# A change to a kernel

A Trainium2 kernel in raw Bass. Each change is traced through the code before it is run; then its result is given, and at the end why.

## The inputs

From the reference program:

~~~python
kernel_name = 'mk_adj_resnorm_d2_adj_r2_d3a5c9'
_drawn_inputs = setup_inputs
def setup_inputs(seed: int=0):
    np.random.seed(seed)
    _w = jnp.asarray
    def _rec_inputs():
        import jax
        import jax.numpy as jnp
        _gk = jax.random.key(seed)
        x = -0.0002928 + 1 * jax.random.normal(jax.random.fold_in(_gk, 1), (2048, 256), jnp.float32)
        _a = jax.random.bernoulli(jax.random.fold_in(_gk, 2), 0.000976562, (2048, 2048))
        adj = _a
        return (x, adj)
    x, adj = _rec_inputs()
    def _L0_gnn_setup():
        import jax, jax.numpy as jnp
        import numpy as np
        N = 4096
        D = 256
        NEG = -1e+30
        key = jax.random.key(seed)
        ks = jax.random.split(key, 5)
        neuron_states = jax.random.normal(ks[0], (N, D), dtype=jnp.float32)
        adjacency = jax.random.bernoulli(ks[1], 0.05, (N, N))
        Wq = jax.random.normal(ks[2], (D, D), dtype=jnp.float32) / np.sqrt(D)
        Wk = jax.random.normal(ks[3], (D, D), dtype=jnp.float32) / np.sqrt(D)
        Wv = jax.random.normal(ks[4], (D, D), dtype=jnp.float32) / np.sqrt(D)
        return {'neuron_states': neuron_states, 'adjacency': adjacency, 'Wq': Wq, 'Wk': Wk, 'Wv': Wv}
    _L0_gnn_all = _L0_gnn_setup()
    _L0_gnn_in = {k: v for k, v in _L0_gnn_all.items() if k in ('Wq', 'Wk', 'Wv')}
    del _L0_gnn_all
    def _L1_gnn_setup():
        import jax, jax.numpy as jnp
        import numpy as np
        N = 4096
        D = 256
        NEG = -1e+30
        key = jax.random.key(seed)
        ks = jax.random.split(key, 5)
        neuron_states = jax.random.normal(ks[0], (N, D), dtype=jnp.float32)
        adjacency = jax.random.bernoulli(ks[1], 0.05, (N, N))
        Wq = jax.random.normal(ks[2], (D, D), dtype=jnp.float32) / np.sqrt(D)
        Wk = jax.random.normal(ks[3], (D, D), dtype=jnp.float32) / np.sqrt(D)
        Wv = jax.random.normal(ks[4], (D, D), dtype=jnp.float32) / np.sqrt(D)
        return {'neuron_states': neuron_states, 'adjacency': adjacency, 'Wq': Wq, 'Wk': Wk, 'Wv': Wv}
    _L1_gnn_all = _L1_gnn_setup()
    _L1_gnn_in = {k: v for k, v in _L1_gnn_all.items() if k in ('Wq', 'Wk', 'Wv')}
    del _L1_gnn_all
    return {'x': x, 'adj': adj, 'L0_gnn_Wq': _L0_gnn_in['Wq'], 'L0_gnn_Wk': _L0_gnn_in['Wk'], 'L0_gnn_Wv': _L0_gnn_in['Wv'], 'L1_gnn_Wq': _L1_gnn_in['Wq'], 'L1_gnn_Wk': _L1_gnn_in['Wk'], 'L1_gnn_Wv': _L1_gnn_in['Wv']}
def setup_inputs(seed=0):
    import zlib
    import numpy as np
    out = dict(_drawn_inputs(seed))
    spreads = {}
    factors = {}
    for name, (base, spread) in spreads.items():
        noise = np.random.default_rng([zlib.crc32(name.encode()), seed]).standard_normal(out[name].shape)
        drawn = base * np.exp(spread * noise) if base else spread * noise
        out[name] = jnp.asarray(drawn.astype(out[name].dtype))
    for name, factor in factors.items():
        out[name] = (out[name] * factor).astype(out[name].dtype)
    return out
~~~

## The kernel

This version passes the check below. Parts that the changes do not touch are left out, as marked.

~~~python
import concourse.bass as bass
from concourse import mybir
from contextlib import ExitStack
F32 = mybir.dt.float32
BF16 = mybir.dt.bfloat16
F16 = mybir.dt.float16
FP8 = mybir.dt.float8e4
U32 = mybir.dt.uint32
I32 = mybir.dt.int32
ALU = mybir.AluOpType
ACT = mybir.ActivationFunctionType
AX = mybir.AxisListType.X
P = 128
N = 2048
D = 256
T = N // P
H = D // P
LAYERS = 2
EPS = 1e-5
BANK = 512
TRUE_AS_FP8 = 2.0 ** -9
NO_EDGE = -(2.0 ** 100)
G = 16
NW = N // G
WT = P // G
QUARTERS = 4
QT = T // QUARTERS
HALVES = 2
HT = T // HALVES
S = 2
KG = 8
KW = S * KG
KO = 8
SLOTS = S + KO
NOBODY = -NO_EDGE / 2
CODES = 2 * KW - S
CODE0 = 127 + 7
LR = KO + 1
PAIRS = T // 2
SETUP = 4
LIST_AT = (0, 64)
CONSTS = 14
LONG = 512
FIRST_PAIRS = 3
FIRST_ROWS = 2 * P * FIRST_PAIRS
AHEAD = 12
EARLY_PAIRS = 2
SHORT = 192
def edges_and_dense(nc, x, adj, wq, wk, wv, out):
    ctx = ExitStack()
    with ctx:
        def sb(name, shape, dt=F32):
            return ctx.enter_context(nc.sbuf_tensor(name, shape, dt))
        def sem(name):
            return ctx.enter_context(nc.semaphore(name))
        x1_dram = nc.dram_tensor("x1_rows", (N, D), F32, kind="Internal").ap()
        X0 = sb("X0", [P, T, D])
        X1 = sb("X1", [P, T, D])
        X = [X0, X1, X0]
        adj_words = sb("adj_words", [P, T, N // 4], U32)
        W = sb("W", [P, LAYERS, 3, H, D])
        M = sb("M", [P, LAYERS, H, D])
        WvT = sb("WvT", [P, LAYERS, H, D])
        ident = sb("ident", [P, P])
        ones = sb("ones", [P, P])
        before = sb("before", [P, P], F16)
# ... lines 67 to 70 left out
        edge = sb("edge", [P, 1])
        iota_w = sb("iota_w", [1, QT, NW], BF16)
        one_h = sb("one_h", [1, P], BF16)
        row = sb("row", [P, 1], I32)
        row_lo = sb("row_lo", [P, 1], I32)
        row_exp = sb("row_exp", [P, 1], I32)
        row_pow = sb("row_pow", [P, 1], I32)
        group = sb("group", [P, WT])
        pack = sb("pack", [P, WT], BF16)
        top = sb("top", [P, T, KW])
        d_u, d_w, d_e = (sb(n, [P, HT, S], U32) for n in "d_u d_w d_e".split())
# ... lines 82 to 89 left out
        shift = sb("shift", [P, T])
        count = sb("count", [P, HALVES])
        per_query = sb("per_query", [P, T, LR], F16)
        own = sb("own", [P, T, P])
# ... lines 94 to 105 left out
        Q = sb("Q", [P, T, D])
# ... lines 107 to 111 left out
        def lent(first, width, dt=F32):
            home = list_room if dt == F32 else list_room.bitcast(dt)
            return home[:, first * HT:(first + width) * HT].rearrange("p (t k) -> p t k", t=HT)
        present = lent(0, CODES)
        codes = lent(CODES, CODES)
        word_u, word_w, first_e, second_e = (lent(2 * CODES + i * KW, KW, U32) for i in range(4))
        first_p, rest, second_p, code1, code2 = (lent(2 * CODES + i * KW, KW) for i in range(4, 9))
        prod = sb("prod", [P, 2 * (S + 1), D])
        dist = sb("dist", [P, HT, P])
# ... lines 121 to 144 left out
        one_qT = row_room[:, 4 * D:5 * D].rearrange("p (h n) -> p h n", h=H)
        bn = row_room[:, 5 * D:5 * D + 6 * T].rearrange("p (t k) -> p t k", t=T)
        mean2, gap, m2, mean, gap2, m2e, var_eps, std, rstd = (
            row_room[:, 5 * D + (6 + i) * T:5 * D + (7 + i) * T] for i in range(9))
        no_edge_ident = sb("no_edge_ident", [P, P], BF16)
        bn_row = sb("bn_row", [P, 6])
        row_top, row_neg_top, row_has, row_total, row_inv, row_scale = (
            sb(n, [P, 1]) for n in "row_top row_neg_top row_has row_total row_inv row_scale".split())
        PS = ctx.enter_context(nc.psum_tensor("PS", [P, 8, BANK], F32))
        names = """w_first w_in x_first_in x_in x_rest_in memsets consts dc packed chained directs counted off_ps off_read shifts
            dist_ready own_ready own_copied own_t_ps own_t_sb l_ps listed over_ready flag m_ps m_sb xt_ps xt_sb q_ps q_sb
            rested qe_ready e_done s_done sk_in sk_ready masked topped me_ready totalled first_in both_in p_ready a_ready
            y_ready y_sb_ready o_ready res stats spread logged rooted scaled normed normed_last x1_first x1_stored stored""".split()
        s = {n: sem(n) for n in names}
        names = """x_again no_edge_set no_edge staged xt_ps xt_sb q_ps q_sb slab scored topped neg_topped has exped
            t_ps t_act t_dve y_ps y_sb o_ps res stat moved inved scaled ln var_ready std_ready rstd_ready kept
            normed stored""".split()
        sa = {n: sem("all_" + n) for n in names}
        a_in = [sem(f"a_in{c}") for c in range(QUARTERS)]
        pause = sb("pause", [P, BANK], BF16)
        d_in = [[sem(f"d_in{t}_{k}") for k in range(S)] for t in range(T)]
        o_in = [sem(f"o_in{t}") for t in range(T)]
        block = ctx.enter_context(nc.Block())
        def too_many(eng):
            eng.wait_ge(s["flag"], 1)
            return eng.If(eng.value_load(over_i[0:1, 0:1], min_val=0, max_val=P))
        def need(eng, name, value):
            if not isinstance(value, int) or value > 0:
                eng.wait_ge(s[name] if isinstance(name, str) else name, value)
        def tile(ap, t):
            return ap[:, bass.ds(t, 1), :].rearrange("p a d -> p (a d)")
        def halves(bank):
            return PS[:, bank, :].rearrange("p (j d) -> p j d", j=2)
        def words(t, g):
            w0, w1 = ((0, FIRST_ROWS // G), (FIRST_ROWS // G, NW))[g]
            return PS[:, t // QT, t % QT * NW + w0:t % QT * NW + w1]
        def grouped(ap):
            return ap.rearrange("p t (g k) -> p t g k", g=S)
        def among(k):
            return 0 <= k < PAIRS
        def expanded(n, j):
            return PS[:, n % 2, j * D:j * D + D]
        def edge_tops(n, p):
            return PS[:, (n + last_pair(p)) % 2, 0:2]
        def summed_at(j):
            return PS[:, 4, j * D:j * D + D]
        def list_bank(h):
            return 5 - 3 * h
        def own_t_bank(c):
            return (1, 3, 6, 7)[c]
        def parts(p):
            return ((0, 1), (1, 2)) if last_pair(p) else ((0, 2),)
        def last_pair(k):
            return k == PAIRS - 1
        def projected_into(j):
            return PS[:, 5 - 2 * j, 0:D]
        QUERIES_IN = ({1: 4, 2: 5, 4: 6, 5: 7}, {0: 11, 1: 12, 2: 13, 4: 14, 5: 15})
        LATE = range(PAIRS, PAIRS + 3)
        def queries_into(z):
            return 5 if z in LATE and z % 2 == 1 else 7
        def products_done(n, j):
            if n < PAIRS or n >= PAIRS + EARLY_PAIRS:
                return 2 * S * n + S * (j + 1)
            return 2 * S * PAIRS + 2 * EARLY_PAIRS + 2 * (n - PAIRS) + j + 1
        def roots_done(n, j=1):
            return n + n // PAIRS + 1 + (1 if last_pair(n % PAIRS) and j == 1 else 0)
        def offsets_done(n):
            return (PAIRS - 2) * (n // PAIRS) + min(n % PAIRS + 1, PAIRS - 2)
        def norms_done(layer, k):
            return (T - 4) * layer + 2 * (k + 1)
        def last_norms_done(layer, t):
            return 4 * layer + t - (T - 4) + 1
        @block.sync
        def _(sp):
            def adjacency(c):
                at_q = c * QT * P // 4
                sp.dma_start(adj_words[:, :, at_q:at_q + QT * P // 4],
                             adj[:, at_q:at_q + QT * P // 4].rearrange("(t p) n -> p t n", p=P)).then_inc(a_in[c], 16)
            def rows_in(t0, t1, name):
                sp.dma_start(X0[:, t0:t1, :], x[P * t0:P * t1, :].rearrange("(t p) d -> p t d", p=P)).then_inc(s[name], 16)
            adjacency(0)
            adjacency(1)
            for i, w in enumerate((wq[0], wk[0])):
                sp.dma_start(W[:, 0, i, :, :], w.rearrange("(h p) d -> p h d", p=P)).then_inc(s["w_first"], 16)
            rows_in(0, QT, "x_first_in")
            adjacency(2)
            adjacency(3)
            rows_in(QT, HT, "x_in")
            for n, i, w in ((0, 2, wv[0]), (1, 0, wq[1]), (1, 1, wk[1]), (1, 2, wv[1])):
                sp.dma_start(W[:, n, i, :, :], w.rearrange("(h p) d -> p h d", p=P)).then_inc(s["w_in"], 16)
            rows_in(HT, T, "x_rest_in")
            for layer, rows, name in ((0, x1_dram, "x1_stored"), (1, out, "stored")):
                for k in range(PAIRS - 1):
                    if k < PAIRS - 2:
                        sp.wait_ge(s["normed"], norms_done(layer, k))
                    else:
                        sp.wait_ge(s["normed_last"], last_norms_done(layer, 2 * k + 1))
                    sp.dma_start(rows[2 * P * k:2 * P * (k + 1), :].rearrange("(t p) d -> p t d", p=P),
                                 X[layer + 1][:, 2 * k:2 * k + 2, :]).then_inc(
                                     s["x1_first" if layer == 0 and k < FIRST_PAIRS else name], 16)
                for t in (T - 2, T - 1):
                    sp.wait_ge(s["normed_last"], last_norms_done(layer, t))
                    sp.dma_start(rows[P * t:P * (t + 1), :], X[layer + 1][:, t, :]).then_inc(s[name], 16)
            sp.wait_ge(s["stored"], 16 * (PAIRS + 1))
            with too_many(sp):
                sp.dma_start(X0[:, :, :], x.rearrange("(t p) d -> p t d", p=P)).then_inc(sa["x_again"], 16)
                sp.wait_ge(sa["normed"], LAYERS * T)
                sp.dma_start(out.rearrange("(t p) d -> p t d", p=P), X[LAYERS][:, :, :]).then_inc(sa["stored"], 16)
                sp.wait_ge(sa["stored"], 16)
        @block.gpsimd
        def _(pool):
# ... lines 256 to 261 left out
            pool.affine_select(out=group[:, :], in_=group[:, :], compare_op=ALU.is_ge, fill=0.0, base=0,
                               pattern=[[-G, WT]], channel_multiplier=1).then_inc(s["memsets"], 1)
            pool.wait_ge(s["memsets"], 5)
            pool.affine_select(out=group[:, :], in_=group[:, :], compare_op=ALU.is_ge, fill=0.0, base=G - 1,
                               pattern=[[G, WT]], channel_multiplier=-1).then_inc(s["consts"], 1)
            pool.iota(iota_w[:, :, :], pattern=[[0, QT], [1, NW]], base=0, channel_multiplier=0,
                      allow_small_or_imprecise_dtypes=True).then_inc(s["consts"], 1)
            pool.memset(one_h[:, :], 1.0).then_inc(s["consts"], 1)
            pool.affine_select(out=ident[:, :], in_=ident[:, :], compare_op=ALU.not_equal, fill=1.0, base=0,
# ... lines 271 to 279 left out
            pool.iota(iota_q[:, :], pattern=[[1, P]], base=0, channel_multiplier=0,
                      allow_small_or_imprecise_dtypes=True).then_inc(s["consts"], 1)
            pool.iota(iota_k[:, :], pattern=[[1, KO]], base=0, channel_multiplier=0,
                      allow_small_or_imprecise_dtypes=True).then_inc(s["consts"], 1)
            pool.iota(edge[:, :], pattern=[[0, 1]], base=0, channel_multiplier=1,
                      allow_small_or_imprecise_dtypes=True).then_inc(s["consts"], 1)
            rests = {"n": 0}
            def rest(width):
                need(pool, "rested", rests["n"])
                pool.memset(pause[:, 0:width], 0.0).then_inc(s["rested"], 1)
                rests["n"] += 1
            def direct_row(rows, t, k):
                pool.indirect_dma_start(xd[:, t, k, :], None, rows,
                                        bass.IndirectOffsetOnAxis(ap=d_row[:, t, k:k + 1], axis=0)).then_inc(d_in[t][k], 16)
            def overflow_row(rows, t):
                pool.indirect_dma_start(xo[:, t, :], None, rows,
                                        bass.IndirectOffsetOnAxis(ap=e_row[:, t:t + 1], axis=0)).then_inc(o_in[t], 16)
            def direct(rows, t, width=SHORT):
                for k in range(S):
                    direct_row(rows, t, k)
                    rest(width)
            def overflow(rows, t):
                overflow_row(rows, t)
                rest(SHORT)
            pool.wait_ge(s["directs"], 1)
            for t in range(3):
                direct(x, t, LONG)
            direct(x, 3)
            pool.wait_ge(s["directs"], 2)
            direct(x, 4)
            direct(x, 5)
            pool.wait_ge(s["listed"], 1)
            for t in range(6):
                overflow(x, t)
            for t in (6, 7):
                direct(x, t)
                overflow(x, t)
            pool.wait_ge(s["directs"], QUARTERS)
            for t in (HT, HT + 1):
                direct(x, t)
            pool.wait_ge(s["listed"], 2)
            for t in (HT, HT + 1):
                overflow(x, t)
            for t in range(HT + 2, T):
                overflow(x, t)
                direct(x, t)
            pool.wait_ge(s["x1_first"], 16 * FIRST_PAIRS)
            for t in range(AHEAD):
                pool.wait_ge(s["first_in"], 2 * (t // 2 + 1))
                direct_row(x1_dram[0:FIRST_ROWS, :], t, 0)
                rest(SHORT)
            pool.wait_ge(s["x1_stored"], 16 * (PAIRS + 1 - FIRST_PAIRS))
            for k in range(PAIRS):
                for t in (2 * k, 2 * k + 1):
                    overflow_row(x1_dram, t)
                    if k > 0:
                        rest(SHORT)
                for t in (2 * k, 2 * k + 1):
                    direct_row(x1_dram, t, 1)
                    if k > 0:
                        rest(SHORT)
                    if t >= AHEAD:
                        direct_row(x1_dram, t, 0)
                        rest(SHORT)
            with too_many(pool):
                pool.memset(no_edge_ident[:, :], 0.0).then_inc(sa["no_edge_set"], 1)
                pool.wait_ge(sa["no_edge_set"], 1)
                pool.affine_select(out=no_edge_ident[:, :], in_=no_edge_ident[:, :], compare_op=ALU.not_equal,
                                   fill=NO_EDGE / TRUE_AS_FP8, base=0, pattern=[[-1, P]],
                                   channel_multiplier=1).then_inc(sa["no_edge"], 1)
                for layer in range(LAYERS):
                    if layer == 0:
                        pool.wait_ge(sa["x_again"], 16)
                    else:
                        pool.wait_ge(sa["normed"], layer * T)
                    with pool.Fori(0, T) as t:
                        pool.wait_ge(sa["xt_ps"], t + (layer * T + 1))
                        pool.tensor_copy(one_row[:, :], tile(X[layer], t)).then_inc(sa["staged"], 1)
                    with pool.Fori(0, T) as t:
                        pool.wait_ge(sa["res"], t + (layer * T + 2))
                        pool.tensor_copy(tile(X[layer + 1], t), new_row[:, :]).then_inc(sa["kept"], 1)
        @block.scalar
        def _(act):
            def weights(n, bank, into, nth):
                act.wait_ge(s["m_ps"], nth)
                act.activation(into[:, n, :, :], PS[:, bank, :].rearrange("p (h d) -> p h d", h=H), ACT.Copy).then_inc(s["m_sb"], 1)
            act.preload_act_table_set("natural_log_exp_and_others")
            def rows_turned(z):
                act.wait_ge(s["xt_ps"], z + 1)
                act.activation(xt[:, z % 2, :, :, :], PS[:, 6, :].rearrange("p (j h n) -> p j h n", j=2, h=H),
                               ACT.Copy).then_inc(s["xt_sb"], 1)
            def queries(z):
                k = z % PAIRS
                act.wait_ge(s["q_ps"], z + 1)
                if z >= PAIRS:
                    act.wait_ge(s["s_done"], 2 * S * (k + 1))
                act.activation(Q[:, 2 * k:2 * k + 2, :], halves(queries_into(z)), ACT.Copy).then_inc(s["q_sb"], 1)
            def distances(h):
                act.wait_ge(s["shifts"], h + 1)
                need(act, "own_ready", HT * h)
                for t in range(HT * h, HT * h + HT):
                    act.activation(dist[:, t % HT, :], iota_q[:, :], ACT.Abs, bias=shift[:, t:t + 1]).then_inc(s["dist_ready"], 1)
            def own_copied(h):
                act.wait_ge(s["own_ready"], HT * (h + 1))
                act.activation(own[:, HT * h:HT * h + HT, :], own_h[:, HT * h:HT * h + HT, :],
                               ACT.Copy).then_inc(s["own_copied"], 1)
            def own_turned(c):
                act.wait_ge(s["own_t_ps"], c + 1)
                act.activation(own_t[:, QT * c:QT * c + QT, :], PS[:, own_t_bank(c), :].rearrange("p (t q) -> p t q", t=QT),
                               ACT.Copy).then_inc(s["own_t_sb"], 1)
            weights(0, 4, M, 1)
            rows_turned(0)
            rows_turned(1)
            queries(0)
            distances(0)
            queries(1)
            own_copied(0)
            rows_turned(2)
            own_turned(0)
            queries(2)
            own_turned(1)
            rows_turned(3)
            distances(1)
            queries(3)
            weights(1, 4, M, 2)
            def exponents(layer, p, a, b):
                n = layer * PAIRS + p
                act.wait_ge(s["topped"], 2 * n + b)
                need(act, "both_in", 2 * (n - 1))
                for j in range(a, b):
                    t = 2 * p + j
                    act.activation(exps[:, n % 2, j, :], slots[:, n % 2, j, :], ACT.Exp, bias=neg_top[:, n % 2, j:j + 1],
                                   scale=-1.0, accum_out=total[:, t:t + 1]).then_inc(s["totalled"], 1)
            def first_rows(layer, p, a, b):
                n = layer * PAIRS + p
                act.wait_ge(s["totalled"], 2 * n + b)
                for j in range(a, b):
                    act.activation(first_row[:, n % 2, j, :], xd[:, 2 * p + j, 0, :], ACT.Copy,
                                   scale=exps[:, n % 2, j, 0:1]).then_inc(s["first_in"], 1)
            def overflow_weights(layer, p, a, b):
                n = layer * PAIRS + p
                act.wait_ge(s["me_ready"], 2 * n + b)
                for j in range(a, b):
                    act.activation(prob[:, n % 2, j:j + 1], edge_tops(n, p)[:, j:j + 1], ACT.Exp,
                                   bias=edge_score[:, n % 2, j:j + 1]).then_inc(s["p_ready"], 1)
                act.wait_ge(s["p_ready"], 2 * n + b)
                need(act, "y_ready", 2 * (n - 1))
                for j in range(a, b):
                    act.activation(weight[:, n % 2, j, :], own_t[:, 2 * p + j, :], ACT.Copy,
                                   scale=prob[:, n % 2, j:j + 1]).then_inc(s["a_ready"], 1)
            def summed(layer, p, a, b):
                n = layer * PAIRS + p
                act.wait_ge(s["y_ready"], 2 * n + b)
                need(act, "o_ready", 2 * (n - 1))
                if last_pair(p):
                    act.activation(y_sb[:, n % 2, a, :, :], summed_at(a).rearrange("p (h n) -> p h n", h=H),
                                   ACT.Copy).then_inc(s["y_sb_ready"], 1)
                else:
                    act.activation(y_sb[:, n % 2, :, :, :], PS[:, 4, :].rearrange("p (j h n) -> p j h n", j=2, h=H),
                                   ACT.Copy).then_inc(s["y_sb_ready"], 2)
            def roots(layer, p, a, b):
                n = layer * PAIRS + p
                act.wait_ge(s["spread"], 2 * n + b)
                if n >= 2:
                    act.wait_ge(s["rooted"], roots_done(n - 2))
                act.activation(log_var[:, n % 2, a:b], moment[:, n % 2, a:b, 1], ACT.Ln, bias=eps[:, 0:1]).then_inc(s["logged"], 1)
                act.wait_ge(s["logged"], roots_done(n, b - 1))
                if n in (PAIRS, PAIRS + 1):
                    act.wait_ge(s["normed_last"], last_norms_done(0, 2 * (n - 2) + 1))
                elif n >= 2:
                    act.wait_ge(s["scaled"], offsets_done(n - 2))
                act.activation(root[:, n % 2, a:b], log_var[:, n % 2, a:b], ACT.Exp, scale=-0.5).then_inc(s["rooted"], 1)
            def normal(layer, p):
                n = layer * PAIRS + p
                act.wait_ge(s["scaled"], offsets_done(n))
                for j in range(2):
                    xn = X[layer + 1][:, 2 * p + j, :]
                    act.activation(xn, xn, ACT.Identity, bias=off_mean[:, n % 2, j:j + 1],
                                   scale=root[:, n % 2, j:j + 1]).then_inc(s["normed"], 1)
# ... lines 459 to 525 left out
        def _(dve):
            chains = {"c": 0, "inv": {}}
            def chain(op):
                op.then_inc(s["chained"], 1)
                chains["c"] += 1
                return chains["c"]
            def chained(nth=None):
                dve.wait_ge(s["chained"], nth or chains["c"])
# ... lines 534 to 539 left out
                dve.scalar_tensor_tensor(out=gap2[:, :], in0=gap[:, :], scalar=0.25, in1=gap[:, :],
                                         op0=ALU.mult, op1=ALU.mult).then_inc(s["ln"], 1)
                dve.tensor_scalar(m2e[:, :], m2[:, :], 1.0 / D, EPS, ALU.mult, ALU.add).then_inc(s["ln"], 1)
                dve.wait_ge(s["ln"], 6 * layer + 6)
                dve.tensor_tensor(var_eps[:, :], m2e[:, :], gap2[:, :], ALU.add).then_inc(s["var_ready"], 1)
                dve.wait_ge(s["std_ready"], layer + 1)
                dve.reciprocal(rstd[:, :], std[:, :]).then_inc(s["rstd_ready"], 1)
                dve.wait_ge(s["rstd_ready"], layer + 1)
            dve.memset(started[:, 0:1], 0.0).then_inc(s["res"], 1)
            dve.wait_ge(s["consts"], 2)
            chain(dve.tensor_scalar(row_lo[:, :], row[:, :], G - 1, None, ALU.bitwise_and))
            chained()
            chain(dve.tensor_scalar(row_exp[:, :], row_lo[:, :], 127 + 9 + 7, None, ALU.add))
            chained()
            chain(dve.tensor_scalar(row_pow[:, :], row_exp[:, :], 23, None, ALU.logical_shift_left))
            chained()
            dve.tensor_scalar(pack[:, :], group[:, :], row_pow[:, :].bitcast(F32), None, ALU.mult).then_inc(s["dc"], 1)
            def largest_words(c):
                dve.wait_ge(s["packed"], c + 1)
                for t in range(QT * c, QT * c + QT):
                    for g in range(S):
                        chain(dve.max(top[:, t, KG * g:KG * g + KG], words(t, g)))
            def direct_rows(c, upto):
                tiles = slice(QT * c, QT * upto)
                n = QT * (upto - c)
                largest = grouped(top[:, tiles, :])[:, :, :, 0]
                chained()
                chain(dve.tensor_copy(d_u[:, 0:n, :], largest))
                chained()
                chain(dve.tensor_scalar(d_w[:, 0:n, :], d_u[:, 0:n, :], NW - 1, None, ALU.bitwise_and))
                chain(dve.tensor_scalar(d_e[:, 0:n, :], largest.bitcast(U32), 23, None, ALU.logical_shift_right))
                chained()
                chain(dve.scalar_tensor_tensor(out=d_code[:, 0:n, :], in0=d_w[:, 0:n, :], scalar=float(G), in1=d_e[:, 0:n, :],
                                               op0=ALU.mult, op1=ALU.add))
                chained()
                dve.tensor_scalar(d_row[:, tiles, :], d_code[:, 0:n, :], float(CODE0), 0.0, ALU.subtract,
                                  ALU.max).then_inc(s["directs"], upto - c)
                chain(dve.tensor_scalar(d_none[:, tiles, :], largest, float(NW), -NO_EDGE, ALU.is_lt, ALU.mult))
            def overflow_codes(h):
                tiles = slice(HT * h, HT * h + HT)
# ... lines 580 to 584 left out
                chained()
                chain(dve.tensor_scalar(word_w, word_u, NW - 1, None, ALU.bitwise_and))
                chain(dve.tensor_tensor(rest, key, first_p, ALU.subtract))
                chained()
                chain(dve.scalar_tensor_tensor(out=code1, in0=word_w, scalar=float(G), in1=first_e, op0=ALU.mult, op1=ALU.add))
                chain(dve.tensor_scalar(second_e, rest.bitcast(U32), 23, None, ALU.logical_shift_right))
                chain(dve.tensor_scalar(second_p.bitcast(U32), rest.bitcast(U32), 0x7F800000, None, ALU.bitwise_and))
                chained()
                chain(dve.scalar_tensor_tensor(out=code2, in0=word_w, scalar=float(G), in1=second_e, op0=ALU.mult, op1=ALU.add))
                for g in range(S):
                    chain(dve.scalar_tensor_tensor(
                        out=codes[:, :, (KG - 1) * g:(KG - 1) * (g + 1)], in0=grouped(key)[:, :, g, 1:KG], scalar=float(NW),
                        in1=grouped(code1)[:, :, g, 1:KG], op0=ALU.is_ge, op1=ALU.mult))
                chain(dve.tensor_tensor(third[:, tiles, :], rest, second_p, ALU.subtract))
                chained()
                chain(dve.scalar_tensor_tensor(out=codes[:, :, KW - S:CODES], in0=rest, scalar=float(NW), in1=code2,
                                               op0=ALU.is_ge, op1=ALU.mult))
                chained()
# ... lines 603 to 609 left out
            def query_lists(h):
                tiles = slice(HT * h, HT * h + HT)
                for t in range(HT):
                    chain(dve.max(nbr[:, HT * h + t, :], codes[:, t, :]))
                chained()
                chain(dve.tensor_scalar(per_query[:, tiles, 0:KO], nbr[:, tiles, :], float(CODE0), None, ALU.subtract))
                chain(dve.tensor_scalar(no_slot[:, tiles, :], nbr[:, tiles, :], 0.0, -NO_EDGE, ALU.is_equal, ALU.mult))
            def starts(h):
                tiles = slice(HT * h, HT * h + HT)
                at_o = LIST_AT[h]
                dve.wait_ge(s["off_ps"], h + 1)
                chained()
                dve.tensor_tensor(shift[:, tiles], start_half[:, tiles], PS[:, list_bank(h), at_o:at_o + HT],
                                  ALU.subtract).then_inc(s["shifts"], 1)
                chain(dve.tensor_copy(per_query[:, tiles, KO], PS[:, list_bank(h), at_o:at_o + HT]))
                chained()
                dve.reduce_max(count[:, h:h + 1], PS[:, list_bank(h), at_o + HT:at_o + 2 * HT], axis=AX).then_inc(s["off_read"], 1)
            def ownership(h):
                tiles = slice(HT * h, HT * h + HT)
                dve.wait_ge(s["dist_ready"], HT * (h + 1))
                dve.tensor_tensor(own_h[:, tiles, :], dist[:, :, :], half[:, tiles, None].to_broadcast([P, HT, P]),
                                  ALU.is_lt).then_inc(s["own_ready"], HT)
# ... lines 632 to 687 left out
            def product(layer, p, j, k):
                n = layer * PAIRS + p
                t = 2 * p + j
                if j == 0 and k == 0:
                    dve.wait_ge(s["q_sb"], n + 1)
                dve.wait_ge(d_in[t][k], 16 * (layer + 1))
                dve.tensor_tensor_reduce(
                    out=prod[:, S * j + (k + n * (n >= PAIRS)) % S, :], in0=Q[:, t, :], in1=xd[:, t, k, :], op0=ALU.mult,
                    op1=ALU.add, scale=-1.0,
                    scalar=d_none[:, t, k:k + 1], accum_out=slots[:, n % 2, j, k:k + 1]).then_inc(s["s_done"], 1)
            def edge_scores(layer, p, a, b):
                n = layer * PAIRS + p
                dve.wait_ge(s["e_done"], 2 * n + b)
                dve.scalar_tensor_tensor(
                    out=score_k[:, n % 2, a:b, :], in0=k_hot[:, 2 * p + a:2 * p + b, :], scalar=-1.0,
                    in1=edge_score[:, n % 2, a:b, None].to_broadcast([P, b - a, KO]), op0=ALU.mult,
                    op1=ALU.mult).then_inc(s["sk_in"], b - a)
            def slot_scores(layer, p, a, b):
                n = layer * PAIRS + p
                dve.wait_ge(s["sk_ready"], 2 * n + b)
                if layer == 1 and p == 5:
                    dve.tensor_copy(over_i[:, :], PS[:, 2, 2 * KO:2 * KO + 1]).then_inc(s["flag"], 1)
                dve.tensor_tensor(slots[:, n % 2, a:b, S:SLOTS], PS[:, 2, a * KO:b * KO].rearrange("p (j k) -> p j k", j=b - a),
                                  no_slot[:, 2 * p + a:2 * p + b, :], ALU.add).then_inc(s["masked"], b - a)
            def tops(layer, p, a, b):
                n = layer * PAIRS + p
                dve.wait_ge(s["masked"], 2 * n + b)
                dve.wait_ge(s["s_done"], products_done(n, b - 1))
                dve.tensor_reduce(out=neg_top[:, n % 2, a:b], in_=slots[:, n % 2, a:b, :], axis=AX,
                                  op=ALU.min).then_inc(s["topped"], b - a)
            def both(layer, p, j):
                n = layer * PAIRS + p
                need(dve, "y_ready", 2 * (n - 1))
                dve.wait_ge(s["first_in"], 2 * n + j + 1)
                dve.scalar_tensor_tensor(out=both_rows[:, n % 2, j, :], in0=xd[:, 2 * p + j, 1, :], scalar=exps[:, n % 2, j, 1:2],
                                         in1=first_row[:, n % 2, j, :], op0=ALU.mult, op1=ALU.add).then_inc(s["both_in"], 1)
            def inverses(layer, p, a, b):
                n = layer * PAIRS + p
                dve.wait_ge(s["totalled"], 2 * n + b)
                last = chain(dve.reciprocal(inv[:, 2 * p + a:2 * p + b], total[:, 2 * p + a:2 * p + b]))
                for j in range(a, b):
                    chains["inv"][2 * n + j] = last
            def residual(layer, p, j):
                n = layer * PAIRS + p
                t = 2 * p + j
                dve.wait_ge(s["o_ready"], 2 * n + j + 1)
                chained(chains["inv"][2 * n + j])
                dve.scalar_tensor_tensor(out=X[layer + 1][:, t, :], in0=projected_into(j), scalar=inv[:, t:t + 1],
                                         in1=X[layer][:, t, :], op0=ALU.mult, op1=ALU.add).then_inc(s["res"], 1)
            def row_stats(layer, p, j):
                n = layer * PAIRS + p
                dve.wait_ge(s["res"], 2 * n + j + 2)
                dve.bn_stats(bn_pair[:, n % 2, j, :], X[layer + 1][:, 2 * p + j, :]).then_inc(s["stats"], 1)
            def moments_of(layer, p, a=0, b=2):
                n = layer * PAIRS + p
                dve.wait_ge(s["stats"], 2 * n + b)
                if n >= 2:
                    dve.wait_ge(s["rooted"], roots_done(n - 2))
                for j in range(a, b):
                    dve.bn_aggr(moment[:, n % 2, j, :], bn_pair[:, n % 2, j, :]).then_inc(s["spread"], 1)
            def mean_offsets(layer, p):
                n = layer * PAIRS + p
                dve.wait_ge(s["rooted"], roots_done(n))
                if n in (PAIRS, PAIRS + 1):
                    dve.wait_ge(s["normed"], norms_done(0, PAIRS - 3))
                elif n >= 2:
                    dve.wait_ge(s["normed"], norms_done((n - 2) // PAIRS, (n - 2) % PAIRS))
                dve.scalar_tensor_tensor(out=off_mean[:, n % 2, :], in0=moment[:, n % 2, :, 0], scalar=-1.0,
                                         in1=root[:, n % 2, :], op0=ALU.mult, op1=ALU.mult).then_inc(s["scaled"], 1)
            def late_norm(layer, k, j):
                n = layer * PAIRS + k
                xn = X[layer + 1][:, 2 * k + j, :]
                dve.wait_ge(s["rooted"], roots_done(n, j))
                dve.tensor_scalar(xn, xn, moment[:, n % 2, j, 0:1], root[:, n % 2, j:j + 1], ALU.subtract,
                                  ALU.mult).then_inc(s["normed_last"], 1)
# ... lines 763 to 836 left out
            with too_many(dve):
                for c, n in enumerate(("xt_ps", "xt_sb", "res", "kept")):
                    dve.memset(started[:, 2 + c:3 + c], 0.0).then_inc(sa[n], 1)
                for layer in range(LAYERS):
                    with dve.Fori(0, T) as t:
                        dve.tensor_scalar(not_adj[:, :, :], adj_words[:, :, bass.ds(t * (P // 4), P // 4)], 0x01010101,
                                          None, ALU.bitwise_xor).then_inc(sa["slab"], 1)
                        dve.wait_ge(sa["scored"], t + (layer * T + 1))
# ... lines 845 to 868 left out
                    with dve.Fori(0, T) as t:
                        xn = tile(X[layer + 1], t)
                        dve.tensor_scalar(xn, xn, mean[:, bass.ds(t, 1)], rstd[:, bass.ds(t, 1)],
                                          ALU.subtract, ALU.mult).then_inc(sa["normed"], 1)
        @block.tensor
        def _(pe):
            def product(n, bank):
                for h in range(H):
                    for e in range(H):
                        last = nc.tensor.matmul(PS[:, bank, h * D:h * D + D], W[:, n, 0, e, h * P:h * P + P], W[:, n, 1, e, :],
                                                start=(e == 0), stop=(e == H - 1))
                last.then_inc(s["m_ps"], 1)
            def turned(n, bank):
                for h in range(H):
                    for e in range(H):
                        last = nc.tensor.transpose(PS[:, bank, h * D + e * P:h * D + e * P + P],
                                                   W[:, n, 2, e, h * P:h * P + P], ident[:, :])
                last.then_inc(s["m_ps"], 1)
            def word_places(c):
                nc.tensor.matmul(PS[:, c, :], one_h[:, :], iota_w[:, :, :].rearrange("o t w -> o (t w)"), start=True, stop=False,
                                 skip_group_check=True)
            def pack_part(c):
                pe.wait_ge(a_in[c], 16)
                for t in range(QT * c, QT * c + QT):
                    for i in range(T):
                        at_w = t % QT * NW + i * WT
                        last = nc.tensor.matmul(PS[:, c, at_w:at_w + WT],
                                                adj_words[:, i, t * (P // 4):(t + 1) * (P // 4)].bitcast(FP8), pack[:, :],
                                                start=False, stop=True, skip_group_check=True)
                last.then_inc(s["packed"], 1)
            def transposes(z):
                need(pe, "xt_sb", z)
                if z == 6:
                    pe.wait_ge(s["own_t_sb"], 3)
                rows = X[z // PAIRS]
                k = z % PAIRS
                if z >= PAIRS:
                    if k < PAIRS - 2:
                        pe.wait_ge(s["normed"], norms_done(0, k))
                    else:
                        pe.wait_ge(s["normed_last"], last_norms_done(0, 2 * k + 1))
                for j in range(2):
                    for h in range(H):
                        at_h = j * D + h * P
                        last = nc.tensor.transpose(PS[:, 6, at_h:at_h + P], rows[:, 2 * k + j, h * P:h * P + P], ident[:, :])
                last.then_inc(s["xt_ps"], 1)
            def queries(z):
                pe.wait_ge(s["xt_sb"], z + 1)
                need(pe, "q_sb", z)
                if z == 6:
                    pe.wait_ge(s["own_t_sb"], 4)
                if z == LATE.start:
                    pe.wait_ge(s["m_sb"], 2)
                if queries_into(z) == 5:
                    pe.wait_ge(s["res"], 2 * PAIRS)
                for j in range(2):
                    for h in range(H):
                        last = nc.tensor.matmul(PS[:, queries_into(z), j * D:j * D + D], xt[:, z % 2, j, h, :], M[:, z // PAIRS, h, :],
                                                start=(h == 0), stop=(h == H - 1))
                last.then_inc(s["q_ps"], 1)
            def offsets(h):
                tiles = slice(HT * h, HT * h + HT)
                at_o = LIST_AT[h]
                pe.wait_ge(s["counted"], h + 1)
                nc.tensor.matmul(PS[:, list_bank(h), at_o:at_o + HT], before[:, :], n_over[:, tiles], start=True, stop=True)
                nc.tensor.matmul(PS[:, list_bank(h), at_o + HT:at_o + 2 * HT], ones_h[:, :], n_over[:, tiles], start=True,
                                 stop=True).then_inc(s["off_ps"], 1)
            def lists(h):
                pe.wait_ge(s["off_read"], h + 1)
                for t in range(HT * h, HT * h + HT):
                    at_l = LIST_AT[h] + 2 * HT + t % HT * LR
                    pe.wait_ge(s["own_ready"], t + 1)
                    last = nc.tensor.matmul(PS[:, list_bank(h), at_l:at_l + LR], own_h[:, t, :], per_query[:, t, :],
                                            start=True, stop=True)
                last.then_inc(s["l_ps"], 1)
            def own_turns(c):
                for t in range(QT * c, QT * c + QT):
                    at_q = t % QT * P
                    last = nc.tensor.matmul(PS[:, own_t_bank(c), at_q:at_q + P], own_h[:, t, :], ident_h[:, :], start=True,
                                            stop=True)
                last.then_inc(s["own_t_ps"], 1)
            def busy(count):
                for i in range(count):
                    nc.tensor.matmul(PS[:, 6, 0:P], ident_h[:, :], before[:, :], start=True, stop=True)
# ... lines 953 to 973 left out
            def expand(layer, p):
                n = layer * PAIRS + p
                if layer == 0 and 2 * p % HT == 0:
                    pe.wait_ge(s["own_copied"], 2 * p // HT + 1)
                pe.wait_ge(s["q_sb"], n + 1)
                need(pe, "p_ready", 2 * n if p == 0 else 2 * (n - 1))
                for j in range(2):
                    last = nc.tensor.matmul(expanded(n, j), own[:, 2 * p + j, :], Q[:, 2 * p + j, :], start=True, stop=True)
                last.then_inc(s["qe_ready"], 1)
            def scatter(layer, p, a, b):
                n = layer * PAIRS + p
                need(pe, "masked", 2 * n + a)
                if layer == 0 and p == 0:
                    pe.wait_ge(s["off_read"], 2)
                if layer == 0 and p == 2:
                    pe.wait_ge(s["listed"], 2)
                if layer == 0 and p == 4:
                    pe.wait_ge(s["own_t_sb"], 3)
                if layer == 0 and p == 6:
                    pe.wait_ge(s["own_t_sb"], 4)
                if layer == 1 and p == 5:
                    pe.wait_ge(s["over_ready"], 1)
                    nc.tensor.matmul(PS[:, 2, 2 * KO:2 * KO + 1], ones[:, :], over2[:, :], start=True, stop=True)
                pe.wait_ge(s["sk_in"], 2 * n + b)
                for j in range(a, b):
                    last = nc.tensor.matmul(PS[:, 2, j * KO:(j + 1) * KO], own_t[:, 2 * p + j, :], score_k[:, n % 2, j, :],
                                            start=True, stop=True)
                last.then_inc(s["sk_ready"], b - a)
            def tops_of_edges(layer, p, a, b):
                n = layer * PAIRS + p
                pe.wait_ge(s["topped"], 2 * n + b)
                if last_pair(p):
                    need(pe, "p_ready", 2 * n + a)
                for j in range(a, b):
                    last = nc.tensor.matmul(edge_tops(n, p)[:, j:j + 1], own[:, 2 * p + j, :], neg_top[:, n % 2, j:j + 1],
                                            start=True, stop=True)
                last.then_inc(s["me_ready"], b - a)
            def sums(layer, p, j):
                n = layer * PAIRS + p
                t = 2 * p + j
                need(pe, "y_sb_ready", 2 * n)
                pe.wait_ge(s["both_in"], 2 * n + j + 1)
                pe.wait_ge(s["a_ready"], 2 * n + j + 1)
                y = summed_at(j)
                for h in range(H):
                    nc.tensor.matmul(y[:, h * P:h * P + P], both_rows[:, n % 2, j, h * P:h * P + P], ident[:, :],
                                     is_transpose=True, start=True, stop=False)
                    last = nc.tensor.matmul(y[:, h * P:h * P + P], xo[:, t, h * P:h * P + P], weight[:, n % 2, j, :],
                                            start=False, stop=True)
                last.then_inc(s["y_ready"], 1)
            def projected(layer, p, j):
                n = layer * PAIRS + p
                pe.wait_ge(s["y_sb_ready"], 2 * n + j + 1)
                need(pe, "res", 2 * n + j)
                if n == 0:
                    pe.wait_ge(s["m_sb"], 4)
                for h in range(H):
                    last = nc.tensor.matmul(projected_into(j), y_sb[:, n % 2, j, h, :], WvT[:, layer, h, :],
                                            start=(h == 0), stop=(h == H - 1))
                last.then_inc(s["o_ready"], 1)
            pe.wait_ge(s["directs"], HALVES)
            expand(0, 0)
            own_turns(0)
            queries(2)
            pe.wait_ge(s["directs"], QUARTERS)
            own_turns(1)
            transposes(3)
            offsets(1)
            queries(3)
            pe.wait_ge(s["w_in"], 64)
            product(1, 4)
            pe.wait_ge(s["own_t_sb"], 2)
            scatter(0, 0, 0, 2)
            tops_of_edges(0, 0, 0, 2)
            pe.wait_ge(s["listed"], 1)
            turned(0, 5)
            turned(1, 3)
            pe.wait_ge(s["x_rest_in"], 16)
            pe.wait_ge(s["m_sb"], 2)
            for layer in range(LAYERS):
                for p in range(PAIRS):
                    z, z1 = QUERIES_IN[layer].get(p), QUERIES_IN[layer].get(p + 1)
                    a, b = parts(p)[0]
# ... lines 1057 to 1071 left out
                    if among(p - 1):
                        projected(layer, p - 1, 1)
                    if layer == 0 and p == 1:
                        lists(1)
                    if layer == 0 and p == 3:
                        pe.wait_ge(s["xt_sb"], 6)
                        own_turns(2)
                        pe.wait_ge(s["q_sb"], 6)
                        own_turns(3)
                    if layer == 0 and p == PAIRS - 2:
                        transposes(LATE.start)
                    if z is not None:
                        queries(z)
                    if z1 is not None:
                        transposes(z1)
# ... lines 1087 to 1152 left out
def kernel(**inputs):
# ... lines 1154 to 1158 left out
    for name, value in inputs.items():
# ... lines 1160 to 1163 left out
        ap[name] = nc.dram_tensor(f"in_{name}", a.shape, mybir.dt.from_np(a.dtype), kind="ExternalInput").ap()
    out = nc.dram_tensor("out", (N, D), F32, kind="ExternalOutput").ap()
# ... lines 1166 to 1169 left out
~~~

## The check

Each version is built for the chip and then run in the instruction-level simulator with its race detector on. The run must end, and the outputs must be finite and agree with the reference within bounds. A version can fail by a data race, a semaphore race, a deadlock, NaN or inf, wrong values, a read of memory that it has not written, or a refusal by the build. The simulator fills memory that was never written with NaN and refuses most reads of bytes that still belong to an earlier tile. The race detector takes semaphore waits and drains, with what follows from them, as order. Queue order serves between TensorE's matmuls and transposes, except in the row-tile case below; on another engine it does not order a compute instruction's write after an earlier compute instruction's read, whatever the distance. It also counts as data races, when nothing orders them, two engines on one PSUM bank and 32-partition quadrant, reads included; two matmuls from different row tiles of one tiling mode into one bank and quadrant; and two Pool instructions in which different Q7 cores both read or both write the same 16 partitions, the cores being counted from each operand's start partition. A wait on an engine's compute instruction covers its earlier compute instructions. Most reads of SBUF or PSUM bytes last written under another tensor's name are refused, padding included.

## Change 1, to the kernel above

~~~diff
--- before.py
+++ after.py
@@ -43,9 +43,9 @@
 LONG = 512
 FIRST_PAIRS = 3
 FIRST_ROWS = 2 * P * FIRST_PAIRS
-AHEAD = 12
+AHEAD = 10
 EARLY_PAIRS = 2
-SHORT = 192
+SHORT = 320
 def edges_and_dense(nc, x, adj, wq, wk, wv, out):
     ctx = ExitStack()
     with ctx:
@@ -160,7 +160,7 @@
             t_ps t_act t_dve y_ps y_sb o_ps res stat moved inved scaled ln var_ready std_ready rstd_ready kept
             normed stored""".split()
         sa = {n: sem("all_" + n) for n in names}
-        a_in = [sem(f"a_in{c}") for c in range(QUARTERS)]
+        a_in = [[sem(f"a_in{c}_{h}") for h in range(HALVES)] for c in range(QUARTERS)]
         pause = sb("pause", [P, BANK], BF16)
         d_in = [[sem(f"d_in{t}_{k}") for k in range(S)] for t in range(T)]
         o_in = [sem(f"o_in{t}") for t in range(T)]
@@ -218,8 +218,10 @@
         def _(sp):
             def adjacency(c):
                 at_q = c * QT * P // 4
-                sp.dma_start(adj_words[:, :, at_q:at_q + QT * P // 4],
-                             adj[:, at_q:at_q + QT * P // 4].rearrange("(t p) n -> p t n", p=P)).then_inc(a_in[c], 16)
+                for h in range(HALVES):
+                    sp.dma_start(adj_words[:, HT * h:HT * h + HT, at_q:at_q + QT * P // 4],
+                                 adj[HT * P * h:HT * P * (h + 1), at_q:at_q + QT * P // 4].rearrange(
+                                     "(t p) n -> p t n", p=P)).then_inc(a_in[c][h], 16)
             def rows_in(t0, t1, name):
                 sp.dma_start(X0[:, t0:t1, :], x[P * t0:P * t1, :].rearrange("(t p) d -> p t d", p=P)).then_inc(s[name], 16)
             adjacency(0)
@@ -320,9 +322,14 @@
             pool.wait_ge(s["listed"], 2)
             for t in (HT, HT + 1):
                 overflow(x, t)
-            for t in range(HT + 2, T):
+            for t in range(HT + 2, T - 2):
                 overflow(x, t)
                 direct(x, t)
+            for t in (T - 2, T - 1):
+                overflow_row(x, t)
+                for k in range(S):
+                    direct_row(x, t, k)
+            rest(LONG)
             pool.wait_ge(s["x1_first"], 16 * FIRST_PAIRS)
             for t in range(AHEAD):
                 pool.wait_ge(s["first_in"], 2 * (t // 2 + 1))
@@ -330,17 +337,19 @@
                 rest(SHORT)
             pool.wait_ge(s["x1_stored"], 16 * (PAIRS + 1 - FIRST_PAIRS))
             for k in range(PAIRS):
+                paced = 0 < k < PAIRS - 1
                 for t in (2 * k, 2 * k + 1):
                     overflow_row(x1_dram, t)
-                    if k > 0:
+                    if paced:
                         rest(SHORT)
                 for t in (2 * k, 2 * k + 1):
                     direct_row(x1_dram, t, 1)
-                    if k > 0:
+                    if paced:
                         rest(SHORT)
                     if t >= AHEAD:
                         direct_row(x1_dram, t, 0)
-                        rest(SHORT)
+                        if paced:
+                            rest(SHORT)
             with too_many(pool):
                 pool.memset(no_edge_ident[:, :], 0.0).then_inc(sa["no_edge_set"], 1)
                 pool.wait_ge(sa["no_edge_set"], 1)
@@ -555,8 +564,8 @@
             chained()
             dve.tensor_scalar(pack[:, :], group[:, :], row_pow[:, :].bitcast(F32), None, ALU.mult).then_inc(s["dc"], 1)
             def largest_words(c):
-                dve.wait_ge(s["packed"], c + 1)
                 for t in range(QT * c, QT * c + QT):
+                    dve.wait_ge(s["packed"], t + 1)
                     for g in range(S):
                         chain(dve.max(top[:, t, KG * g:KG * g + KG], words(t, g)))
             def direct_rows(c, upto):
@@ -888,14 +897,16 @@
                 nc.tensor.matmul(PS[:, c, :], one_h[:, :], iota_w[:, :, :].rearrange("o t w -> o (t w)"), start=True, stop=False,
                                  skip_group_check=True)
             def pack_part(c):
-                pe.wait_ge(a_in[c], 16)
-                for t in range(QT * c, QT * c + QT):
-                    for i in range(T):
-                        at_w = t % QT * NW + i * WT
-                        last = nc.tensor.matmul(PS[:, c, at_w:at_w + WT],
-                                                adj_words[:, i, t * (P // 4):(t + 1) * (P // 4)].bitcast(FP8), pack[:, :],
-                                                start=False, stop=True, skip_group_check=True)
-                last.then_inc(s["packed"], 1)
+                for h in range(HALVES):
+                    pe.wait_ge(a_in[c][h], 16)
+                    for t in range(QT * c, QT * c + QT):
+                        for i in range(HT * h, HT * h + HT):
+                            at_w = t % QT * NW + i * WT
+                            last = nc.tensor.matmul(PS[:, c, at_w:at_w + WT],
+                                                    adj_words[:, i, t * (P // 4):(t + 1) * (P // 4)].bitcast(FP8), pack[:, :],
+                                                    start=False, stop=True, skip_group_check=True)
+                        if h == HALVES - 1:
+                            last.then_inc(s["packed"], 1)
             def transposes(z):
                 need(pe, "xt_sb", z)
                 if z == 6:
~~~

### Trace

1. The diff, hunk by hunk.
 - Constants: `AHEAD` 12 to 10, `SHORT` 192 to 320 (the width of the pool's pause memset).
 - `a_in`: four semaphores become a 4 by 2 list.
 - `adjacency(c)`: one load of `adj_words` becomes two, by tile halves 0..7 and 8..15, each with its own semaphore.
 - Pool, layer 0: tiles 14 and 15 issue `xo` and `xd` gathers without pauses, then `rest(LONG)`.
 - Pool, layer 1: pauses are dropped for the last pair; the `AHEAD` split moves.
 - DVE `largest_words`: the wait on `packed` moves inside the tile loop and counts tiles.
 - PE `pack_part`: the loop becomes half, then tile, then `i`; `packed` is raised once per tile in the second half. It writes PSUM bank `c`.

2. Constants. `rest(width)` does `pool.memset(pause[:, 0:width], 0.0)`. `pause` is `[P, BANK]` with BANK 512, so 320 and 512 fit. Each call first does `need(pool, "rested", rests["n"])`, so the next memset of the same bytes follows the completion of the previous one. This closes.

3. Semaphore capacity. The `s` names come to 58, the `sa` names to 32, `d_in` is 32, `o_in` 16 and `a_in` becomes 8, so 146 in total. The Trainium skill gives 256 per NeuronCore. This closes for the printed names.

4. The adjacency loads. For c=0, h=0: the destination is `adj_words[:, 0:8, 0:128]`, the source `adj[0:1024, 0:128]` rearranged to `p 8 128`. For h=1: tiles 8..15 and rows 1024..2047. For c=3, h=1: columns 384..511. The shapes match, and the eight regions are disjoint and cover the buffer. Each semaphore gets a single 16 and the PE waits for 16, so no other increment can meet the wait. Is every word loaded before its matmul reads it? In half h, `i` runs `HT*h` to `HT*h+7`, after `pe.wait_ge(a_in[c][h], 16)`. Tile t of c reads columns `t*32..t*32+31`; c=0 gives 0..127. That closes.

5. Pool, the late gathers of layer 0. Before them the pool has waited for `s["directs"], QUARTERS` and `s["listed"], 2`, so `d_row` and `e_row` for tiles 14 and 15 are complete. The gathers write separate `xd[:, t, k, :]` and `xo[:, t, :]`, with separate semaphores. Removing pauses takes away no data wait, since `rested` orders only the memsets.

6. Pool, layer 1 with `AHEAD = 10`. The early loop covers t=0..9 with k=0, waiting for `first_in` at 2, 2, 4, 4, ... 10, 10, which is after the ScalarE read of `xd[:, t, 0, :]`. Tiles 10..15 now take `direct_row(x1_dram, t, 0)` in the pair loop, after `x1_stored` at 16*6. The last stores depend on `normed_last` of the last rows of layer 0, and these on the residuals, so layer 0's reads of those rows are done. The source is then the whole `x1_dram`, with `x1_first` also waited for. Does any tile get k=0 twice or never? `t >= AHEAD` selects exactly 10..15. In the pair loop k=0 and k=7 go unpaced, four and six gathers respectively. No order is lost here.

7. PE accumulation. `word_places(c)` writes the whole of bank c with `start=True, stop=False`; then every `at_w` gets one matmul with `start=False`. `at_w = t % 4 * 128 + i * 8`: t=0, i=0 is 0; t=0, i=15 is 120; t=3, i=15 is 504, ending at 512. The reordered loops still touch each eight-column block once, and no new `start=True` appears, so the has-written bits stay set. The values are as before.

8. The count on `packed`. For c=0, half 0 raises nothing. In half 1, t=0 ends with 1, t=1 with 2, t=2 with 3, t=3 with 4; c=3 ends with 16. The DVE waits for `t + 1`: 1 for t=0, 16 for t=15. The counts agree, and no wait exceeds what is raised. The increment is on the tile's i=15 matmul, and a wait covers the PE's earlier matmuls, half 0 included. So the columns of tile t are complete before `dve.max` reads them.

9. Is the bank free when the DVE reads it? `words(t, g)` is `PS[:, t // QT, t % QT * NW + w0 : ...]`, with NW=128. For t=0 it is bank 0, columns 0..47 and 48..127, on 128 partitions. The DVE starts this read after `dve.wait_ge(s["packed"], 1)`. On the PE, the instruction after the one that raises `packed` to 1 is, for t=1, i=8, a matmul into `PS[:, 0, 192:200]`: bank 0 again, since `PS[:, c, ...]` holds all four tiles of a quarter (4 * 128 = 512 columns, one bank).

10. What could order those two? Between t=0 and t=1 of half 1, `pack_part` has no wait; its only waits are `pe.wait_ge(a_in[c][h], 16)` at the head of each half, which carry no DVE progress. The 24 matmuls of tiles 1, 2 and 3 go on into bank 0 while the DVE is released. On the DVE side, the wait of 1 covers only the matmuls up to t=0, i=15. So the read of `words(0, 0)` and the matmul at columns 192..199 have no path in either direction.

11. Do disjoint columns save it? The Trainium skill's PSUM page says that a TensorE write and a VectorE read in one bank and 32-partition quadrant collide even at different columns, and that guarding must be by bank, not by address. The operands span all 128 partitions, so the quadrants are shared. The check counts this as a data race.

12. Did the old wait close this? It was `dve.wait_ge(s["packed"], c + 1)` with `packed` raised after the last matmul of the quarter, so bank c was finished before any read of it. The new wait frees the DVE for t=0, 1 and 2 of each quarter early; only t=3 follows all of the bank's matmuls. The same pair recurs in banks 1, 2 and 3.

13. Weighing. The loads, the semaphores, the gathers and the pack values hold as printed. The remaining fault is the DVE's `max` over a bank that the PE is still filling, unordered on every schedule and met in the first quarter, before any output or later stage. Lines left out, such as the calls of `pack_part`, cannot put a wait inside its loop. The forecast is a PSUM bank conflict reported as a data race, first between `dve.max` on `words(0, ...)` and the matmuls of tile 1.

Verdict before the run: it fails with a data race (chance of passing: 3 in 100).

### Result

The version failed with a data race.

~~~text
PsumBankConflict: PSUM bank conflict (core 0): DVE READ(PS) and the earlier PE WRITE(PS) both use PSUM bank 0, partitions 0-31, and nothing orders them: the earlier instruction is PE instruction #68 and engine DVE is only synchronized with PE instructions through #44.
Prior Instruction I-2624 :  PE Matmult out=[dt.float32@PS_set+504:[[4096, 128], [1, 8]]] in=[dt.bfloat16@pack_set:[[8, 128], [1, 8]], dt.float8e4@adj_words_set+31104:[[32768, 128], [1, 128]]] start_tensor_calc=False stop_tensor_calc=True tile_size=(128, 128) tile_position=(0, 0)  update:S[packed]++1
Current Instruction I-1356 : DVE Max wait:S[packed]>=1 out=[dt.float32@top_set:[[256, 128], [1, 8]]] in=[dt.float32@PS_set:[[4096, 128], [1, 48]]]  update:S[chained]++1
~~~

## Trying a fix

Steps 9 to 12 found it. Prior I-2624, PE #68, writes `PS_set+504`, tile 3's `i=15` block; current I-1356 reads 48 columns at `S[packed]>=1`. That wait reaches only #44, 24 matmuls earlier. `largest_words(c)` needs bank c's last tile count, `QT * (c + 1)`.

~~~diff
--- before.py
+++ after.py
@@ -565,6 +565,6 @@
             dve.tensor_scalar(pack[:, :], group[:, :], row_pow[:, :].bitcast(F32), None, ALU.mult).then_inc(s["dc"], 1)
             def largest_words(c):
+                dve.wait_ge(s["packed"], QT * (c + 1))
                 for t in range(QT * c, QT * c + QT):
-                    dve.wait_ge(s["packed"], t + 1)
                     for g in range(S):
                         chain(dve.max(top[:, t, KG * g:KG * g + KG], words(t, g)))
~~~

`packed` reaches 4, 8, 12 and 16 at the last matmul of banks 0 to 3, so every `dve.max` follows all writes to its bank. The split loads and the new gather pacing stay. The sixteen increments match the waits, so no deadlock arises here. The remaining risk is a left-out wait on `packed` that still counts quarters, or a later fault that the first one hid; the printed gathers carry their own data waits, so passing is likely. Chance of passing: 88 in 100.

The patched version passed the check.

The run confirms that waiting for a quarter's last count clears the conflict, with the split loads and the new gather pacing still in place; no run tested those hunks alone, and the patched version was not run on a chip. The patch cures the fault. It gives up the start of `dve.max` on a quarter's early tiles; raising `packed` once per quarter, with the wait back at `c + 1`, would mend it too.

## Why change 1 failed

The rule that decides the case comes from the check text and the Trainium skill's PSUM page: two engines on one bank and 32-partition quadrant must be ordered, whatever columns they touch. Before the change, one `packed` increment after a quarter's last matmul protected the reads.

On a chip the skill page gives `PSUM_COLLISION` with mostly wrong reads if the accesses overlap; that is not run here.

The trace in hindsight. The forecast of a PSUM bank conflict was right. Steps 9 to 11 decided it and hold.

Step 13 is false in "first between `dve.max` on `words(0, ...)` and the matmuls of tile 1": the message pairs `dve.max` with the last matmul of tile 3.

The patched version keeps the split loads of step 4 and the gathers of steps 5 and 6 and passed, which speaks for them. Step 13 touched on left-out calls of `pack_part` but did not rest on them.

To carry over. When a completion signal from TensorE is split into finer steps so that another engine can read sooner, check that each remaining TensorE write goes to a different PSUM bank or 32-partition quadrant from those being read, or is ordered against the read, and that a later write to the bank and quadrant read is ordered after the reader.
